# A change to a kernel

A Trainium2 kernel in raw Bass. Each change is traced through the code before it is run; then its result is given, and at the end why.

## The inputs

The reference program's inputs, by name, type and shape:

~~~text
x: float32 [2, 64, 64, 128]
L0_conv_w_qkv: float32 [128, 384]
L0_conv_pos_emb_h: float32 [127, 32]
L0_conv_pos_emb_w: float32 [127, 32]
L1_conv_w_in: float32 [128, 512]
L1_conv_conv_w: float32 [3, 3, 1, 256]
L1_conv_conv_b: float32 [256]
L1_conv_w_xproj: float32 [256, 40]
L1_conv_w_dt: float32 [8, 256]
L1_conv_b_dt: float32 [256]
L1_conv_A_log: float32 [256, 16]
L1_conv_D_param: float32 [256]
L1_conv_ln_w: float32 [256]
L1_conv_ln_b: float32 [256]
L1_conv_w_out: float32 [256, 128]
L2_attn_w_query: float32 [128, 128]
L2_attn_w_key: float32 [128, 128]
L2_attn_w_value: float32 [128, 128]
L2_ffn_sigma: float32 [16]
L2_ffn_phi: float32 [4096, 16]
L2_ffn_M_u: float32 [4, 3, 128, 128]
L2_ffn_M_phi_plus: float32 [4, 16, 128, 128]
L2_ffn_M_phi_minus: float32 [4, 16, 128, 128]
L2_ffn_log_weights: float32 [4]
L2_ffn_gumbel: float32 [4]
L3_attn_Wk: float32 [8, 64, 128]
L3_attn_Wq: float32 [8, 64, 128]
L3_attn_Wv: float32 [8, 128, 128]
L3_ffn_router_w: float32 [128, 8]
L3_ffn_router_b: float32 [8]
L3_ffn_expert_w: float32 [8, 128, 128]
L3_ffn_expert_b: float32 [8, 128]
~~~

## The kernel

This version passes the check below. Parts that the changes do not touch are left out, as marked.

~~~python
from contextlib import ExitStack
import concourse.bass as bass
from concourse import mybir
F32 = mybir.dt.float32
F32R = mybir.dt.float32r
ALU = mybir.AluOpType
ACT = mybir.ActivationFunctionType
AX = mybir.AxisListType
P = 128
BATCH = 2
SIDE = 64
L = SIDE * SIDE
TOK = BATCH * L
TW = 512
NT = TOK // TW
NTB = L // TW
KT = L // P
class Mem:
# ... lines 19 to 32 left out
    def sb(self, name, shape, dtype=F32):
        return self.stack.enter_context(self.nc.sbuf_tensor(f"{self.stage}_{name}", shape, dtype))
    def ps(self, name, shape, dtype=F32):
        return self.stack.enter_context(self.nc.psum_tensor(f"{self.stage}_ps_{name}", shape, dtype))
    def sem(self, name):
        self.held.append(self.stack.enter_context(self.nc.semaphore(f"{self.stage}_sem_{name}")))
        return self.held[-1]
# ... lines 40 to 43 left out
        self.eng, self.sem, self.n = eng, sem, 0
# ... lines 45 to 49 left out
    def link(self, ins):
        self.step(ins)
        self.done()
# ... lines 53 to 56 left out
        xs = m.sb("x", [P, TOK])
# ... lines 58 to 143 left out
        xs, xc, sq = m.sb("x", [P, TOK]), m.sb("centred", [P, TOK]), m.sb("square", [P, TOK])
        cm, ident = m.sb("channel_mean", [P, P]), m.sb("ident", [P, P])
# ... lines 146 to 238 left out
        cm, ident = m.sb("channel_mean", [P, P]), m.sb("ident", [P, P])
# ... lines 240 to 323 left out
                normalise(t)
def bias_attention(nc, stage, xn, att, w_heads, emb_h, emb_w, cells_in, ident_in, sums, inverses):
# ... lines 326 to 364 stand in the diff
    with Mem(nc, stage) as m:
# ... lines 366 to 392 stand in the diff
        emptied, summed, inverted, divided = m.sem("emptied"), m.sem("summed"), m.sem("inverted"), m.sem("divided")
        sum_out, sum_in, inverse_out, inverse_in, stored = (
            m.sem(n) for n in ("sum_out", "sum_in", "inverse_out", "inverse_in", "stored"))
        block = m.block()
        def f(ap):
            return ap.bitcast(F32)
        def scored_at(row, i): return row * KT + (i + 1 + 2 * KT)
        def expd_at(row, i): return row * KT + (i + 5)
        def weighed_at(row, i): return row * KT + (i + 1 + SLOTS)
# ... lines 402 to 406 left out
        def wait_probs_free(eng, row, i):
            if i % SLOTS == DVE_SLOT:
                eng.wait_ge(low_dve, row * ON_DVE + (i // SLOTS + 1))
            else:
                eng.wait_ge(low_pool, row * ON_POOL + (pool_tiles_before(i) + 1))
        @block.sync
        def _(sp):
            for dst, src in ((raw_eh, emb_h), (raw_ew, emb_w), (ident, ident_in), (xs, cells_in)):
                sp.dma_start(dst[:], src).then_inc(const, 16)
# ... lines 416 to 444 stand in the diff
                sp.dma_start(sums, dn[2 * D:2 * D + 1, :]).then_inc(sum_out, 16)
                sp.wait_ge(sum_out, row * 16 + 16)
                sp.dma_start(col[:, :], sums.rearrange("a (p c) -> (a p) c", c=QT)).then_inc(sum_in, 16)
            def spread_inverses(row):
                sp.wait_ge(inverted, row + 1)
                sp.dma_start(inverses.rearrange("a (p c) -> (a p) c", c=QT), rc[:, :]).then_inc(inverse_out, 16)
                sp.wait_ge(inverse_out, row * 16 + 16)
                sp.dma_start(wide[:, :], inverses.to_broadcast((D, TW))).then_inc(inverse_in, 16)
            def store(row):
                it, j = row // NTB, row % NTB
# ... lines 455 to 461 stand in the diff
                copy_rows(it, 0)
# ... lines 463 to 470 stand in the diff
                        store(row0 + j - 1)
                    if j == 1:
# ... lines 473 to 483 left out
            sp.wait_ge(stored, 16 * ITS * NTB)
        @block.tensor
        def _(pe):
# ... lines 487 to 493 stand in the diff
                pe.wait_ge(split, it * SPLITS + (off * SPLITS + splits(n)))
            def job(it, off, n):
# ... lines 496 to 504 left out
                if n == 0:
                    pe.wait_ge(w_in, it * 16 + (off * 16 + 16))
                    pe.wait_ge(image_in, it * 16 + (off * 16 + 16))
                o = ps[:, place[n], :]
# ... lines 509 to 522 stand in the diff
                n = number["v", half]
                if k == 0:
                    made(it, off, before[n] + 1)
# ... lines 526 to 544 stand in the diff
                    at = slice(j * TW + k * P, j * TW + (k + 1) * P)
                    ins = pe.matmul(ps[:, TURNED, k * SIDE:(k + 1) * SIDE], r32[:, at], ident[0:SIDE, 0:SIDE], start=True, stop=True)
# ... lines 547 to 552 left out
            def score(it, j, i):
                row, slot = it * NTB + j, j % 2
                if i == 0:
                    pe.wait_ge(ql_in[slot], it * (QL_LOADS * NTB // 2) + ((j // 2 + 1) * QL_LOADS + 1))
                pe.wait_ge(expd, expd_at(row, i - 2 if i < 2 else i - 3))
                o, keys, queries = ps[:, i % 3, :], slice(i * P, (i + 1) * P), slice(j * TW, (j + 1) * TW)
                one, two, q_side = km[:, keys], k2[:, keys], qm[:, queries]
                if j == NTB - 1:
# ... lines 561 to 567 stand in the diff
                pe.matmul(o, two, ql[:, slot, i // (KT // GROUPS), :], start=False, stop=True).then_inc(scored, 1)
            def weigh(it, j, i):
# ... lines 570 to 578 left out
            def begin(it, off, i):
                for n, (tile, kind, t) in enumerate(plan):
                    if tile == i and kind != "v":
                        job(it, off, n)
# ... lines 583 to 599 stand in the diff
                        if i == READY:
                            turn(row + 1)
                    if i + 2 < KT:
# ... lines 603 to 609 stand in the diff
                    elif j:
                        weigh(it, j - 1, KT + i - LAG)
# ... lines 612 to 639 stand in the diff
            def take(it, off, n):
                kind, t = jobs[n]
# ... lines 642 to 660 stand in the diff
                    t0 = t * KT // 2
                    ins = act.activation(vv[:, t0:t0 + KT // 2, 0:D], bank.rearrange("p (t d) -> p t d", d=D), ACT.Copy)
                ins.then_inc(copied, 1)
            def exponentials(row, i):
                act.wait_ge(scored, scored_at(row, i))
                wait_probs_free(act, row, i)
                act.activation(pt[:, i % SLOTS, :], ps[:, i % 3, :], ACT.Exp)
                act.wait_ge(weighed, weighed_at(row, i - SLOTS))
                act.activation(ph[:, i % SLOTS, :], ps[:, i % 3, :], ACT.Exp).then_inc(expd, 1)
# ... lines 670 to 699 stand in the diff
            dve.sem_inc(emptied, 2)
            dve.sem_inc(divided, 1)
            dve.sem_inc(max_taken, 2)
            dve.sem_inc(shifted, 1)
            for s in ql_in:
# ... lines 705 to 722 stand in the diff
                dve.wait_ge(weighed, weighed_at(row, KT - 1))
                if row:
# ... lines 725 to 735 left out
            def divide_last(row):
                dve.wait_ge(inverse_in, 16 * (row + 1))
                dve.wait_ge(emptied, row + 3)
# ... lines 739 to 751 stand in the diff
                dve.tensor_reduce(mx[:, :], mx64[:, :, :], AX.X, ALU.max).then_inc(max_ok, 1)
            def shift(row):
                j = row % NTB
                dve.wait_ge(turned, row + 1)
# ... lines 756 to 762 stand in the diff
                dve.wait_ge(expd, expd_at(row, i))
                dve.wait_ge(weighed, weighed_at(row, i - SLOTS))
                dve.tensor_tensor(pl[:, slot, :], pt[:, slot, :], f(ph[:, slot, :]), ALU.subtract).then_inc(low_dve, 1)
            def split_job(it, kind, t):
# ... lines 767 to 793 stand in the diff
                    step(*at)
            in_order(head(0, lambda tile: tile))
            for it in range(ITS):
                for j in range(NTB):
                    row = it * NTB + j
                    work = [(i + 1.6, take_low, row, i) for i in range(DVE_SLOT, KT, SLOTS)]
# ... lines 800 to 806 stand in the diff
                        work += head(it + 1, lambda tile: tile)
                    in_order(work)
# ... lines 809 to 811 left out
INNER_TILES, STATES, RANK, DIRS = 2, 16, 8, 4
SPAN, STEPS, HALF = 64, 63, 32
SPANS = (L - 1) // STEPS
def scan_order(image, direction):
    part, (step, _), base = list(image.ap[0]), image.ap[1], image.offset
# ... lines 817 to 823 left out
def mamba_prepare(nc, stage, xn, u_img, delta, du_t, b_t, c_windows, w_in, conv_w, conv_b, w_x, w_dt, b_dt, ident_in):
# ... lines 825 to 828 left out
    PIECE = 2 * TW
    PIECES = L // PIECE
    last = NTB - 1
    plan = []
# ... lines 833 to 853 left out
    number = {job: n for n, job in enumerate(plan)}
# ... lines 855 to 858 left out
        kind, b, ct, t = job
# ... lines 860 to 869 left out
    with Mem(nc, stage) as m:
        xs, wi = m.sb("xn", [P, L]), m.sb("w_in", [P, INNER_TILES * P])
        cw, cb, bd = m.sb("conv_w", [P, INNER_TILES, 9]), m.sb("conv_b", [P, INNER_TILES]), m.sb("b_dt", [P, INNER_TILES])
        wx, ident = m.sb("w_x", [P, INNER_TILES, 2 * STATES + RANK]), m.sb("ident", [P, P])
# ... lines 874 to 882 left out
        high, low = m.sb("delta_u_high", [P, 4, TW], F32R), m.sb("delta_u_low", [P, 4, TW], F32R)
        cv = m.sb("convolution", [P, 2, TW])
        ps = m.ps("all", [P, 8, TW])
# ... lines 886 to 928 left out
        def _(pe):
# ... lines 930 to 948 left out
            for n, job in enumerate(plan):
# ... lines 950 to 954 left out
                cols, bank = slice(t * TW, (t + 1) * TW), ps[:, n % 8, :]
# ... lines 956 to 976 left out
        def _(act):
            def take_logs(b, ct):
                for piece in range(PIECES):
                    cols = slice(piece * PIECE, (piece + 1) * PIECE)
# ... lines 981 to 1128 left out
    GROUPS = BATCH * SPANS * INNER_TILES
    UNITS = GROUPS * DIRS
    X, H, CH, STAT = 3, 12, 3, 3
    PAIRS_PER_IMAGE = (SPANS + 1) // 2
    PAIRS = BATCH * PAIRS_PER_IMAGE
# ... lines 1134 to 1142 left out
        first = pair % PAIRS_PER_IMAGE * 2
        return pair // PAIRS_PER_IMAGE, first, min(2, SPANS - first)
    def units_of(pair):
        b, first, count = spans_of(pair)
# ... lines 1147 to 1154 left out
        rows = m.sb("b_rows", [P, 2, 2, ROW_SETS, STATES])
        diag = m.sb("b_diagonals", [P, 2, 2, STATES * HALF], F32R)
        ones, ident = m.sb("steps", [P, HALF]), m.sb("ident", [P, P])
# ... lines 1158 to 1164 left out
        const, held, exp_a, a_ok, zeroed = (m.sem(n) for n in ("const", "held", "exp_a", "a_ok", "zeroed"))
# ... lines 1166 to 1169 left out
        diag_ok, decay_ok, driven, led, scanned, weighed, summed, y_taken = (m.sem(n) for n in (
            "diag_ok", "decay_ok", "driven", "led", "scanned", "weighed", "summed", "y_taken"))
# ... lines 1172 to 1362 left out
        part = m.sb("direction", [P, RING, L])
# ... lines 1364 to 1369 left out
        mean, ident, epst = m.sb("inner_mean", [P, P]), m.sb("ident", [P, P]), m.sb("eps", [P, 1])
# ... lines 1371 to 1373 left out
        const, own, eps_ok = m.sem("const"), m.sem("own"), m.sem("eps_ok")
# ... lines 1375 to 1583 left out
    SCALE = float(P) ** -0.5
    QT, KC = TW // P, L // TW
    UNITS = QT * KC
    BLOCKS = BATCH * NTB
    JOBS = 3 * NTB
    SLOTS, LAG = 8, 4
# ... lines 1590 to 1594 left out
        xs = m.sb("xn", [P, L])
        w = m.sb("w", [P, 3, P])
        ident, ones = m.sb("ident", [P, P]), m.sb("ones", [P, 1])
        basis, turned_k, mix = m.sb("basis", [P, P]), m.sb("k_in_basis", [P, P]), m.sb("q_to_k", [P, P])
        qh, ql = m.sb("q_high", [P, L], F32R), m.sb("q_low", [P, L], F32R)
# ... lines 1600 to 1602 left out
        mx8, mx = m.sb("max_chunks", [P, QT, KC]), m.sb("max", [P, QT])
        pt = m.sb("probs", [P, SLOTS, TW])
        ph, pl = m.sb("probs_high", [P, SLOTS, TW], F32R), m.sb("probs_low", [P, SLOTS, TW], F32R)
# ... lines 1606 to 1612 left out
        parts = m.sb("m_parts", [P, 2, 2, P], F32R)
        res, o = m.sb("x", [P, 2, TW]), m.sb("out", [P, 2, TW])
        ps = m.ps("all", [P, 8, TW])
        MAX0, OUT0, ACC = 3, 5, 7
        const, ones_ok = m.sem("const"), m.sem("ones_ok")
# ... lines 1618 to 1621 left out
        max_filled, max_taken, max_ok = m.sem("max_filled"), m.sem("max_taken"), m.sem("max_ok")
        turned, shifted = m.sem("turned"), m.sem("shifted")
        scored, expd, rounded, low_ok = m.sem("scored"), m.sem("expd"), m.sem("rounded"), m.sem("low_ok")
        weighed, added = m.sem("weighed"), m.sem("added")
        summed, recip, spread, inverted = m.sem("summed"), m.sem("recip"), m.sem("spread"), m.sem("inverted")
        scaled, done = m.sem("scaled"), m.sem("done")
# ... lines 1628 to 1633 left out
        def f(ap):
            return ap.bitcast(F32)
# ... lines 1636 to 1705 left out
                def max_unit(row, u, head=False):
                    if u == 0:
                        pe.wait_ge(fetched, row + 1)
                    if u == 1:
                        pe.wait_ge(inverted, row + 1 if head else row)
                    if u >= 2:
                        pe.wait_ge(max_taken, row * UNITS + (u - 1))
                    at = slice(u // KC * P, (u // KC + 1) * P)
                    keys = slice(u % KC * TW, (u % KC + 1) * TW)
                    pe.matmul(ps[:, MAX0 + u % 2, :], qn[:, at], kh[:, keys], start=True, stop=True).then_inc(max_filled, 1)
# ... lines 1716 to 1720 left out
                def score(row, queries, i, head=False):
                    if i == 0:
                        pe.wait_ge(shifted, row + 1)
                    if i >= 3:
                        pe.wait_ge(rounded, row * KT + (i - 2))
                    elif i < 2 and not head:
                        pe.wait_ge(rounded, row * KT + (i - 1))
                    bank, keys = ps[:, i % 3, :], slice(i * P, (i + 1) * P)
                    pe.matmul(bank, kh[:, keys], qh[:, queries], start=True, stop=False)
                    pe.matmul(bank, kh[:, keys], ql[:, queries], start=False, stop=False)
                    pe.matmul(bank, kl[:, keys], qh[:, queries], start=False, stop=True).then_inc(scored, 1)
# ... lines 1732 to 1749 left out
                def attend(row, start, slot, head=False, tail=False):
                    queries, following = bass.ds(start, TW), bass.ds(start + TW, TW)
                    for i in range(KT):
                        if i == SUMS_AT and not head:
                            column_sums(row - 1)
                        if i == INVERSE_AT and not head:
                            spread_inverse(row - 1)
                        if not tail:
                            for u in range(units_before(i), units_before(i + 1)):
                                max_unit(row + 1, u)
                            if i == TURN_AT:
                                turn(row + 1)
                        if i + 2 < KT:
                            score(row, queries, i + 2)
                        elif not tail:
                            score(row + 1, following, i + 2 - KT)
                        if i >= LAG:
                            weigh(row, i - LAG, slot)
                        elif not head:
                            weigh(row - 1, KT + i - LAG, 1 - slot)
                    if tail:
                        for i in range(KT - LAG, KT):
                            weigh(row, i, slot)
                        column_sums(row)
                        pe.wait_ge(inverted, row + 1)
                        spread_inverse(row)
# ... lines 1776 to 1969 left out
        xs = kept.sb("xn", [P, BATCH, L + pad])
        layer_norm_kept(nc, stage + "_ln", x, y, xs, pad, channel_mean, ident_in, 1e-5)
        ident, mu, mr = m.sb("ident", [P, P]), m.sb("m_u", [P, 4, TAPS * P]), m.sb("m_range", [P, RANGES, TAPS * P])
# ... lines 1973 to 1976 left out
        shifted, expd = m.sem("shifted"), m.sem("expd")
# ... lines 1978 to 1981 left out
        GROUPS = SIDE // SLOTS_EACH
# ... lines 1983 to 2069 left out
    JOBS = 4 + 2 * QUADS
    with Mem(nc, stage) as m:
        first, second = m.sb("first", [P, 2, P]), m.sb("second", [P, 2, 32, P])
        ph, pm = m.sb("phi", [SIDE, SIDE, FILTERS]), m.sb("phi_midway", [P, FILTERS, SIDE])
        mid = m.sb("midway", [P, P, P])
        ps = m.ps("all", [P, 8, TW])
# ... lines 2076 to 2149 left out
    SETS, UNITS = FILTERS, 2 * FILTERS
    PAIRS = FILTERS // 2
    PER = 4
    SLOTS, RING = 4, 6
# ... lines 2154 to 2171 left out
        ps = m.ps("all", [P, SLOTS, PER, 2, P])
# ... lines 2173 to 2291 left out
    FIRST, TURN, SECOND, JOBS = 0, 2 * BINS, 2 * BINS + QUADS, 2 * BINS + QUADS + SIDE // 4
    with Mem(nc, stage) as m:
        first = m.sb("first", [P, 2, BINS, 2, P])
        second, masked = m.sb("second", [P, 2, 2, 32, 2]), m.sb("second_masked", [P, 2, 2, 32, 2])
        ident = m.sb("ident", [P, P])
        mid = m.sb("midway", [P, 2, 2, 32, P])
        ps = m.ps("all", [P, 8, TW])
# ... lines 2299 to 2303 left out
        half = BINS // 2
# ... lines 2305 to 2381 left out
def norm_kept(nc, stage, xs, xc, cm, ident, eps, loads=()):
# ... lines 2383 to 2467 left out
def linear_attention(nc, stage, xs, res, ident, wks, wqs, wvs):
    H, KQ = 8, 64
# ... lines 2470 to 2542 left out
def experts(nc, stage, xs, res, out, ident, rw, rb, ew, rank, expert_b):
    E, BLK = 8, TOK // P
    GROUP = P // E
    ON_VECTOR = 4
    PAIRS = BLK // 2
    with Mem(nc, stage) as m:
# ... lines 2549 to 2554 left out
        x_part, parts = m.sb("x_part", [P, 2, 2, P]), m.sb("late_experts", [P, 2, E - ON_VECTOR, 2, P])
# ... lines 2556 to 2560 left out
        logits, gated, shifted, expd, mixed, turned, turned_ok = (
            m.sem(n) for n in ("logits", "gated", "shifted", "expd", "mixed", "turned", "turned_ok"))
# ... lines 2563 to 2603 left out
        def _(act):
# ... lines 2605 to 2607 left out
            for t in range(BLK):
                pair, half = t // 2, t % 2
# ... lines 2610 to 2613 left out
                for e in range(ON_VECTOR, E):
                    act.activation(parts[:, pair % 2, e - ON_VECTOR, half, :], ex_ps[:, t % 2, e * P:(e + 1) * P], ACT.Copy,
                                   scale=gate[:, t, e:e + 1]).then_inc(late_ok, 1)
# ... lines 2617 to 2635 left out
        def _(dve):
# ... lines 2637 to 2665 left out
            for t in range(BLK):
                pair, half = t // 2, t % 2
# ... lines 2668 to 2671 left out
                for e in range(ON_VECTOR):
                    part, weighed = sums[e % 2], ex_ps[:, t % 2, e * P:(e + 1) * P]
# ... lines 2674 to 2683 left out
def tail(nc, stage, xs, out, a):
    H, KQ, E = 8, 64, 8
    with Mem(nc, stage) as keep:
        xc = keep.sb("xn", [P, TOK])
        ident, cm = keep.sb("ident", [P, P]), keep.sb("channel_mean", [P, P])
        wks, wvs, wqs = keep.sb("wk", [P, H * KQ]), keep.sb("wv", [P, H * P]), keep.sb("wq", [KQ, H, P])
        rw, rb, rank = keep.sb("router_w", [P, E]), keep.sb("router_b", [P, E]), keep.sb("rank", [P, E])
        ew = keep.sb("expert_w", [P, E * P])
# ... lines 2692 to 2699 left out
        return nc.dram_tensor(name, shape, F32, kind="Internal").ap()
# ... lines 2701 to 2724 left out
        xs = stream.sb("x", [P, TOK])
# ... lines 2726 to 2734 left out
def layout(i):
# ... lines 2736 to 2738 left out
    side, e32 = np.eye(SIDE, dtype=np.float32), np.eye(32, dtype=np.float32)
    near = np.repeat(np.tile(np.eye(16, dtype=np.float32), (1, 4)), SIDE, 1)
    def rows(v):
# ... lines 2742 to 2749 left out
    slow, fast, slot = np.arange(32), np.arange(SIDE), np.arange(SIDE)
# ... lines 2751 to 2764 left out
    return {
        "x": i["x"].reshape(TOK, P).T,
        "group_mean": np.kron(np.eye(P // 4, dtype=np.float32), np.full((4, 4), 0.25, np.float32)),
# ... lines 2768 to 2774 stand in the diff
        "w_in": i["L1_conv_w_in"][:, :2 * P], "w_gate": i["L1_conv_w_in"][:, 2 * P:], "conv_w": tiles(i["L1_conv_conv_w"].reshape(9, 2 * P).T), "conv_b": i["L1_conv_conv_b"].reshape(2, P).T,
        "w_x": tiles(np.concatenate([w_x[:, 8:40], w_x[:, :8]], 1)), "w_dt": i["L1_conv_w_dt"],
# ... lines 2777 to 2801 left out
~~~

## The check

Each version is built for the chip and then run in the instruction-level simulator with its race detector on. The run must end, and the outputs must be finite and agree with the reference within bounds. A version can fail by a data race, a semaphore race, a deadlock, NaN or inf, wrong values, a read of memory that it has not written, or a refusal by the build. The simulator fills memory that was never written with NaN and refuses most reads of bytes that still belong to an earlier tile. The race detector takes semaphore waits and drains, with what follows from them, as order. Queue order serves between TensorE's matmuls and transposes, except in the row-tile case below; on another engine it does not order a compute instruction's write after an earlier compute instruction's read, whatever the distance. It also counts as data races, when nothing orders them, two engines on one PSUM bank and 32-partition quadrant, reads included; two matmuls from different row tiles of one tiling mode into one bank and quadrant; and two Pool instructions in which different Q7 cores both read or both write the same 16 partitions, the cores being counted from each operand's start partition. A wait on an engine's compute instruction covers its earlier compute instructions. Most reads of SBUF or PSUM bytes last written under another tensor's name are refused, padding included.

## Change 1, to the kernel above

~~~diff
--- before.py
+++ after.py
@@ -326,39 +326,43 @@
     HEADS, D = 4, 32
     SCALE = 1.0 / float(D) ** 0.5
     QT, KC = TW // P, L // TW
-    UNITS = QT * KC
+    HALVES, ROWS_EACH = 2, 16
+    PAIRS = QT * (SIDE // ROWS_EACH)
+    HALF = SIDE // HALVES
     ITS = BATCH * HEADS
     GROUPS, NEAR = 4, 16
     SLOTS, LAG = 8, 3
     DVE_SLOT = 5
     ON_DVE = KT // SLOTS
     ON_POOL = KT - ON_DVE
-    EARLY, READY = 12, 19
-    LAST = slice(L - TW, L)
-    plan = [(0, "q", 0), (0, "q", 1), (1, "q", 2), (2, "q", 3), (2, "q", 4), (3, "q", 5), (4, "q", 6), (4, "q", 7),
-            (5, "k", 7), (6, "k", 0), (6, "h", 0), (7, "h", 1), (7, "h", 2), (8, "h", 3), (8, "k", 1), (9, "h", 4), (9, "h", 5),
-            (10, "h", 6), (10, "h", 7), (11, "w", 0), (11, "w", 1), (12, "w", 2), (12, "k", 2), (13, "w", 3), (13, "w", 4),
-            (14, "w", 5), (15, "w", 6), (15, "w", 7), (16, "k", 3), (18, "k", 4), (22, "k", 5), (26, "k", 6), (27, "v", 0), (KT, "v", 1)]
+    EARLY, READY, FILL = 6, 19, 3
+    ASIDE = 2 * TW
+    LAST = slice(L - ASIDE, L)
+    plan = [(t - 10, "q", t) for t in range(NTB)]
+    plan += [(1, "w", 0), (1, "h", 0), (2, "w", 1), (3, "k", 7), (3, "w", 2), (4, "h", 1), (4, "w", 3), (5, "k", 6), (5, "w", 4),
+             (6, "h", 2), (6, "w", 5), (7, "k", 0), (7, "w", 6), (8, "h", 3), (8, "w", 7), (9, "k", 1), (9, "h", 4), (10, "h", 5),
+             (11, "h", 6), (12, "k", 2), (12, "h", 7), (16, "k", 3), (18, "k", 4), (22, "k", 5), (27, "v", 0), (KT, "v", 1)]
     jobs = [(kind, t) for _, kind, t in plan]
-    place = [(3, 4, 7)[n % 3] if n < 13 else (3, 4, 5, 7)[n % 4] if n < 28 else (5, 7)[n % 2] for n in range(len(plan))]
+    place = [3 + t % 2 if kind == "q" else (3, 4, 7)[n % 3] if tile < 9 else (5, 7)[n % 2] for n, (tile, kind, t) in enumerate(plan)]
     number = {job: n for n, job in enumerate(jobs)}
-    for kind, t, bank in (("k", 5, 5), ("k", 6, 5), ("v", 0, 7), ("v", 1, 5)):
+    for kind, t, bank in (("k", 4, 7), ("k", 5, 5), ("v", 0, 7), ("v", 1, 5)):
         place[number[kind, t]] = bank
     before = [max((k for k in range(n) if place[k] == place[n]), default=None) for n in range(len(plan))]
-    JOBS, SPLITS = len(jobs), sum(kind != "h" for kind, _ in jobs)
-    FIRST_KEYS = (7, 0, 1, 2, 3, 4, 5, 6)
-    FIRST_UNITS = {16: 3, 17: 3, 18: 3, 19: 3, 20: 3, 21: 3, 22: 2, 23: 2, 24: 2, 25: 2, 26: 2, 27: 2, 28: 2}
-    QL_LOADS = 16 * (2 + 2 * GROUPS)
+    JOBS, SPLITS = len(jobs), sum(kind not in ("q", "h") for kind, _ in jobs)
+    FIRST_KEYS = (3, 0, 1, 2)
+    FIRST_PAIRS = {11: 1, 12: 1, 13: 1, 14: 1, 15: 1, 16: 1, 17: 1, 18: 1, 20: 1, 21: 1, 22: 1, 23: 1, 25: 1, 26: 1, 27: 2}
+    QL_LOADS = 16 * (1 + 2 * GROUPS)
     MAX0, OUT0, TURNED = 3, 5, 7
+    TWO, THREE = slice(2 * D, 3 * D), slice(3 * D, 4 * D)
     def splits(n):
-        return sum(kind != "h" for kind, _ in jobs[:n])
-    def units(row_in_head, i):
+        return sum(kind not in ("q", "h") for kind, _ in jobs[:n])
+    def pairs(row_in_head, i):
         part = []
         if row_in_head + 1 < NTB:
-            done, to_do = (EARLY, UNITS - EARLY) if row_in_head else (0, UNITS)
+            done, to_do = (EARLY, PAIRS - EARLY) if row_in_head else (FILL, PAIRS - FILL)
             part += [(row_in_head + 1, done + u) for u in range(to_do) if u * READY // to_do == i]
-        if row_in_head + 2 < NTB and i >= KT - EARLY:
-            part.append((row_in_head + 2, i - (KT - EARLY)))
+        if row_in_head + 2 < NTB and i >= KT - 2 * EARLY and i % 2 == 0:
+            part.append((row_in_head + 2, (i - (KT - 2 * EARLY)) // 2))
         return part
     def pool_tiles_before(i):
         return sum(k % SLOTS != DVE_SLOT for k in range(i))
@@ -366,27 +370,29 @@
         xs = m.sb("xn", [P, L])
         w = m.sb("w", [P, 2 * P + D])
         raw_eh, raw_ew = m.sb("raw_emb_h", [P, 2 * SIDE - 1]), m.sb("raw_emb_w", [P, 2 * SIDE - 1])
-        eh, ew = m.sb("emb_h", [P, 2 * SIDE], F32R), m.sb("emb_w", [P, 2 * SIDE], F32R)
         ident = m.sb("ident", [P, P])
-        km, k2 = m.sb("k_high_and_column", [P, L], F32R), m.sb("k_low_and_cell", [P, L], F32R)
-        q_last, k_last, k2_last = (m.sb(n, [P, TW], F32R) for n in ("q_of_last", "k_high_of_last", "k_low_of_last"))
-        qm, qc = m.sb("q_and_column_bias", [P, L], F32R), m.sb("q_parts", [P, L], F32R)
+        km, k2 = m.sb("k_parts_and_column", [P, L], F32R), m.sb("cell_and_k_high", [P, L], F32R)
+        q_last = m.sb("q_of_last", [P, TW], F32R)
+        k_last, k2_last = (m.sb(n, [P, ASIDE], F32R) for n in ("k_parts_of_last", "k_high_of_last"))
+        qm, qc = m.sb("q_and_column_bias", [P, L], F32R), m.sb("q_low_and_column_low", [P, L], F32R)
         ql = m.sb("q_and_row_bias", [P, 2, GROUPS, TW], F32R)
-        r32 = m.sb("row_bias", [SIDE, L])
+        bias_and_q = m.sb("row_bias_and_q", [P, L])
+        r32, q_raw = bias_and_q[0:SIDE, :], bias_and_q[:, :]
         r1 = m.sb("row_bias_shifted", [SIDE, TW])
         rh, rl = m.sb("row_bias_high", [SIDE, TW], F32R), m.sb("row_bias_low", [SIDE, TW], F32R)
         vv = m.sb("v_parts", [P, KT, P], F32R)
-        mx64, mx = m.sb("max_by_row", [P, QT, SIDE]), m.sb("max", [P, QT])
+        mx2, mx64, mx = m.sb("max_by_half", [P, QT, HALVES, SIDE]), m.sb("max_by_row", [P, QT, SIDE]), m.sb("max", [P, QT])
         pt = m.sb("probs", [P, SLOTS, TW])
         ph, pl = m.sb("probs_high", [P, SLOTS, TW], F32R), m.sb("probs_low", [P, SLOTS, TW], F32R)
         dn, num, o32 = m.sb("weighed", [3 * D, TW]), m.sb("numerator", [D, TW]), m.sb("out", [D, TW])
         col, rc, wide = m.sb("sums", [P, QT]), m.sb("inverse", [P, QT]), m.sb("inverse_wide", [D, TW])
         ps = m.ps("all", [P, 8, TW])
-        const, parts_ok, tables_ok = m.sem("const"), m.sem("parts_ok"), m.sem("tables_ok")
-        image_in, w_in, qm_in, last_in = m.sem("image_in"), m.sem("w_in"), m.sem("qm_in"), m.sem("last_in")
+        const, tables_ok = m.sem("const"), m.sem("tables_ok")
+        image_in, w_in, last_in = m.sem("image_in"), m.sem("w_in"), m.sem("last_in")
         filled, copied, split = m.sem("filled"), m.sem("copied"), m.sem("split")
         max_filled, max_taken, max_ok = m.sem("max_filled"), m.sem("max_taken"), m.sem("max_ok")
         bias_turned, turned, own, shifted = m.sem("bias_turned"), m.sem("turned"), m.sem("own"), m.sem("shifted")
+        high_made = m.sem("high_made")
         ql_in = [m.sem("ql_in0"), m.sem("ql_in1")]
         scored, expd, weighed = m.sem("scored"), m.sem("expd"), m.sem("weighed")
         low_pool, low_dve = m.sem("low_pool"), m.sem("low_dve")
@@ -416,29 +422,30 @@
             sp.wait_ge(tables_ok, 1)
             sp.dma_start(xs[:, :], xn[:, 0:L]).then_inc(image_in, 16)
             sp.dma_start(w[:, :], w_heads[0:P, :]).then_inc(w_in, 16)
-            def copy_q(it):
-                sp.wait_ge(split, it * SPLITS + NTB)
-                sp.dma_start(f(qm[0:D, :]), f(qc[0:D, :])).then_inc(qm_in, 16)
-                sp.dma_start(f(qm[D:2 * D, :]), f(qc[2 * D:3 * D, :])).then_inc(qm_in, 16)
             def copy_last(it):
                 sp.wait_ge(copied, (it + 1) * JOBS)
                 sp.wait_ge(split, (it + 1) * SPLITS)
                 sp.wait_ge(scored, scored_at(it * NTB, -1))
-                for dst, src in ((q_last, qm), (k_last, km), (k2_last, k2)):
+                sp.dma_start(f(q_last[:, :]), f(qm[:, L - TW:L])).then_inc(last_in, 16)
+                for dst, src in ((k_last, km), (k2_last, k2)):
                     sp.dma_start(f(dst[:, :]), f(src[:, LAST])).then_inc(last_in, 16)
             def copy_common(it, j):
                 row, slot, cols = it * NTB + j, j % 2, slice(j * TW, (j + 1) * TW)
                 if j == 0:
                     sp.wait_ge(split, it * SPLITS + splits(number["w", NTB - 1] + 1))
                 sp.wait_ge(scored, scored_at(row, -1 - KT))
-                for rows in (slice(0, D), slice(SIDE, P)):
-                    src = f(qc[rows, cols]).rearrange("p (a t) -> p a t", a=1)
-                    sp.dma_start(f(ql[rows, slot, :, :]), src.to_broadcast((rows.stop - rows.start, GROUPS, TW))).then_inc(ql_in[slot], 16)
+                src = f(qc[D:P, cols]).rearrange("p (a t) -> p a t", a=1)
+                sp.dma_start(f(ql[D:P, slot, :, :]), src.to_broadcast((P - D, GROUPS, TW))).then_inc(ql_in[slot], 16)
             def copy_rows(it, j):
                 row, slot = it * NTB + j, j % 2
-                sp.wait_ge(shifted, row + 2)
-                for g in range(GROUPS):
-                    for first, part in ((D, rh), (D + NEAR, rl)):
+                for first, part in ((0, rh), (NEAR, rl)):
+                    if part is rh:
+                        sp.wait_ge(high_made, row + 1)
+                    elif j:
+                        sp.wait_ge(shifted, row + 2)
+                    else:
+                        break
+                    for g in range(GROUPS):
                         sp.dma_start(f(ql[first:first + NEAR, slot, g, :]), f(part[g * NEAR:(g + 1) * NEAR, :])).then_inc(ql_in[slot], 16)
             def send_sums(row):
                 sp.wait_ge(summed, row + 1)
@@ -455,7 +462,6 @@
                 b, h = it // HEADS, it % HEADS
                 sp.wait_ge(divided, row + 2)
                 sp.dma_start(att[h * D:(h + 1) * D, b * L + j * TW:b * L + (j + 1) * TW], o32[:, :]).then_inc(stored, 16)
-            copy_q(0)
             for it in range(ITS):
                 row0 = it * NTB
                 copy_common(it, 0)
@@ -463,8 +469,6 @@
                 for j in range(NTB):
                     if j + 1 < NTB:
                         copy_common(it, j + 1)
-                    elif it + 1 < ITS:
-                        copy_q(it + 1)
                     if row0 + j >= 1:
                         send_sums(row0 + j - 1)
                         spread_inverses(row0 + j - 1)
@@ -487,7 +491,6 @@
             pe.sem_inc(scored, 2 * KT)
             pe.sem_inc(weighed, SLOTS)
             pe.wait_ge(const, 64)
-            pe.wait_ge(parts_ok, 1)
             pe.wait_ge(tables_ok, 1)
             def made(it, off, n):
                 pe.wait_ge(copied, it * JOBS + (off * JOBS + n))
@@ -509,14 +512,20 @@
                 if kind in ("q", "k"):
                     part = 0 if kind == "q" else 1
                     ins = pe.matmul(o, w[:, part * P:(part + 1) * P], xs[:, t * TW:(t + 1) * TW], start=True, stop=True)
-                else:
+                elif kind == "h":
                     for k in range(8):
                         x = 8 * t + k
-                        if kind == "h":
-                            table, moving = eh, qc[:, x * SIDE:(x + 1) * SIDE]
-                        else:
-                            table, moving = ew, qc[:, :].rearrange("d (x y) -> d y x", y=SIDE)[:, x, :]
-                        ins = pe.matmul(o[0:SIDE, k * SIDE:(k + 1) * SIDE], table[:, SIDE - 1 - x:2 * SIDE - 1 - x], moving, start=True, stop=True)
+                        ins = pe.matmul(o[0:SIDE, k * SIDE:(k + 1) * SIDE], raw_eh[TWO, SIDE - 1 - x:2 * SIDE - 1 - x],
+                                        q_raw[TWO, x * SIDE:(x + 1) * SIDE], start=True, stop=True)
+                else:
+                    by_column = q_raw.rearrange("d (x y) -> d y x", y=SIDE)
+                    for k in range(8):
+                        y = 8 * t + k
+                        for rows, first, out in ((THREE, SIDE - 1 - y, D), (TWO, SIDE - 1 - y + HALF, 3 * D)):
+                            pe.matmul(o[out:out + HALF, k * SIDE:(k + 1) * SIDE], raw_ew[rows, first:first + HALF], by_column[rows, y, :],
+                                      start=True, stop=True)
+                    for rows, out in ((TWO, 0), (THREE, 2 * D)):
+                        ins = pe.matmul(o[out:out + D, :], ident[rows, rows], by_column[rows, 8 * t:8 * t + 8, :], start=True, stop=True)
                 ins.then_inc(filled, 1)
             def project_v(it, off, t):
                 half, k = t // (KT // 2), t % (KT // 2)
@@ -526,19 +535,20 @@
                 ins = pe.matmul(ps[:, place[n], k * D:(k + 1) * D], xs[:, t * P:(t + 1) * P], w[:, 2 * P:2 * P + D], start=True, stop=True)
                 if k == KT // 2 - 1:
                     ins.then_inc(filled, 1)
-            def max_unit(row, j, u):
-                pe.wait_ge(max_taken, row * UNITS + (u + 1))
-                at, keys = slice(j * TW + u // KC * P, j * TW + (u // KC + 1) * P), slice(u % KC * TW, (u % KC + 1) * TW)
-                pe.matmul(ps[:, MAX0 + u % 2, :], qm[:, at], km[:, keys], start=True, stop=True).then_inc(max_filled, 1)
-            def first_unit(it, off, u):
-                chunk = FIRST_KEYS[u // QT]
-                if u == 0:
-                    pe.wait_ge(qm_in, it * 32 + (off * 32 + 32))
-                if u % QT == 0:
-                    made(it, off, max(number["w", NTB - 1], number["k", chunk]) + 1)
-                pe.wait_ge(max_taken, it * (NTB * UNITS) + (off * NTB * UNITS + u + 1))
-                at, keys = slice(u % QT * P, (u % QT + 1) * P), slice(chunk * TW, (chunk + 1) * TW)
-                pe.matmul(ps[:, MAX0 + u % 2, :], qm[:, at], km[:, keys], start=True, stop=True).then_inc(max_filled, 1)
+            def both_halves(at, chunk):
+                rows = slice(chunk * ROWS_EACH, (chunk + 1) * ROWS_EACH)
+                low, high = (k.rearrange("p (x y) -> p x y", y=SIDE) for k in (km[0:SIDE, :], k2[SIDE:P, :]))
+                pe.matmul(ps[:, MAX0, :], qm[0:SIDE, at], low[:, rows, 0:HALF], start=True, stop=True)
+                pe.matmul(ps[:, MAX0 + 1, :], qm[SIDE:P, at], high[:, rows, HALF:SIDE], start=True, stop=True).then_inc(max_filled, 1)
+            def max_pair(row, j, p):
+                pe.wait_ge(max_taken, row * (2 * PAIRS) + (2 * p + 2))
+                both_halves(slice(j * TW + p // QT * P, j * TW + (p // QT + 1) * P), p % QT)
+            def first_pair(it, off, p):
+                chunk = FIRST_KEYS[p // QT]
+                if p % QT == 0:
+                    made(it, off, max(number["w", NTB - 1], number["k", 2 * chunk], number["k", 2 * chunk + 1]) + 1)
+                pe.wait_ge(max_taken, it * (NTB * 2 * PAIRS) + (off * NTB * 2 * PAIRS + 2 * p + 2))
+                both_halves(slice(p % QT * P, (p % QT + 1) * P), chunk)
             def turn_bias(row, j):
                 pe.wait_ge(shifted, row + 1)
                 for k in range(QT):
@@ -561,7 +571,7 @@
                     if i == 0:
                         pe.wait_ge(last_in, it * 48 + 48)
                     q_side = q_last[:, :]
-                    if i >= KT - TW // P:
+                    if i >= KT - ASIDE // P:
                         keys = slice(i * P - LAST.start, (i + 1) * P - LAST.start)
                         one, two = k_last[:, keys], k2_last[:, keys]
                 pe.matmul(o, one, q_side, start=True, stop=False)
@@ -583,17 +593,17 @@
                 if 20 <= i < 28:
                     for t in range(2):
                         project_v(it, off, 2 * (i - 20) + t)
-                first = sum(count for tile, count in FIRST_UNITS.items() if tile < i)
-                for u in range(first, first + FIRST_UNITS.get(i, 0)):
-                    first_unit(it, off, u)
+                first = sum(count for tile, count in FIRST_PAIRS.items() if tile < i)
+                for p in range(first, first + FIRST_PAIRS.get(i, 0)):
+                    first_pair(it, off, p)
                 if i == 28:
                     made(it, off, number["v", 0] + 1)
                     turn_bias(it * NTB + off * NTB, 0)
             def attend(it, j, following):
                 row = it * NTB + j
                 for i in range(KT):
-                    for block_of, u in units(j, i):
-                        max_unit(it * NTB + block_of, block_of, u)
+                    for block_of, p in pairs(j, i):
+                        max_pair(it * NTB + block_of, block_of, p)
                     if j + 1 < NTB:
                         if i == 4:
                             turn_bias(row + 1, j + 1)
@@ -603,7 +613,9 @@
                         score(it, j, i + 2)
                     elif j + 1 < NTB:
                         score(it, j + 1, i + 2 - KT)
-                    if following:
+                    if following == 1:
+                        begin(it, 1, i - KT)
+                    if following == 2:
                         begin(it, 1, i)
                     if i >= LAG:
                         weigh(it, j, i - LAG)
@@ -612,28 +624,24 @@
                 if j == NTB - 1:
                     for i in range(KT - LAG, KT):
                         weigh(it, j, i)
-                    if following:
+                    if following == 2:
                         start(it, 1)
             def start(it, off):
                 row = it * NTB + off * NTB
                 turn(row)
                 for t in range(KT // 2, KT):
                     project_v(it, off, t)
-                made(it, off, number["k", 6] + 1)
-                if off:
-                    for i in range(2):
-                        score(it + 1, 0, i)
-                else:
-                    for i in range(2):
-                        score(it, 0, i)
-            for i in range(KT):
+                made(it, off, number["k", 5] + 1)
+                for p in range(FILL):
+                    max_pair(row + 1, 1, p)
+                for i in range(2):
+                    score(it + off, 0, i)
+            for i in range(-KT, KT):
                 begin(0, 0, i)
             start(0, 0)
-            with pe.Fori(0, ITS - 1) as it:
+            for it in range(ITS):
                 for j in range(NTB):
-                    attend(it, j, j == NTB - 1)
-            for j in range(NTB):
-                attend(ITS - 1, j, False)
+                    attend(it, j, max(0, j + 3 - NTB) if it + 1 < ITS else 0)
         @block.scalar
         def _(act):
             act.sem_inc(expd, 4)
@@ -642,19 +650,14 @@
                 cols, bank = slice(t * TW, (t + 1) * TW), ps[:, place[n], :]
                 act.wait_ge(filled, it * JOBS + (off * JOBS + n + 1))
                 if kind == "q":
-                    if off and t == 0:
-                        for s in ql_in:
-                            act.wait_ge(s, it * (QL_LOADS * NTB // 2) + (QL_LOADS * NTB // 2 + 1))
-                    ins = act.activation(qc[:, cols], bank, ACT.Copy)
+                    ins = act.activation(q_raw[SIDE:P, cols], bank[SIDE:P, :], ACT.Copy)
                 elif kind == "k":
-                    ins = act.activation(km[0:SIDE, cols], bank[0:SIDE, :], ACT.Copy, scale=SCALE)
+                    ins = act.activation(km[0:D, cols], bank[0:D, :], ACT.Copy, scale=SCALE)
                 elif kind == "h":
-                    if off and t == 0:
-                        act.wait_ge(shifted, it * NTB + (NTB + 1))
                     ins = act.activation(r32[:, cols], bank[0:SIDE, :], ACT.Copy)
                 elif kind == "w":
-                    dst = qm[SIDE:P, :].rearrange("p (x y) -> p y x", y=SIDE)[:, 8 * t:8 * t + 8, :]
-                    ins = act.activation(dst, bank[0:SIDE, :].rearrange("p (y x) -> p y x", x=SIDE), ACT.Copy)
+                    dst = qm[:, :].rearrange("p (x y) -> p y x", y=SIDE)[:, 8 * t:8 * t + 8, :]
+                    ins = act.activation(dst, bank.rearrange("p (y x) -> p y x", x=SIDE), ACT.Copy)
                 else:
                     if off:
                         act.wait_ge(weighed, weighed_at(it * NTB + (NTB - 1), KT // 2 - 1 if t == 0 else KT - 1))
@@ -670,30 +673,44 @@
             def block_of(row):
                 for i in range(KT):
                     exponentials(row, i)
-            for n in range(JOBS):
+            def copy_low_rows(it, off):
+                act.wait_ge(shifted, it * NTB + (off * NTB + 2))
+                for g in range(GROUPS):
+                    act.dma_start(f(ql[NEAR:D, 0, g, :]), f(rl[g * NEAR:(g + 1) * NEAR, :])).then_inc(ql_in[0], 16)
+            for n in range(JOBS - 1):
                 take(0, 0, n)
+            copy_low_rows(0, 0)
+            take(0, 0, JOBS - 1)
             with act.Fori(0, ITS - 1) as it:
-                with act.Fori(0, NTB - 1) as j:
+                for j in range(NTB - 2):
                     block_of(it * NTB + j)
+                for i in range(KT):
+                    exponentials(it * NTB + (NTB - 2), i)
+                    for n, (tile, kind, t) in enumerate(plan):
+                        if tile == i - 1 - KT:
+                            take(it, 1, n)
                 for i in range(KT):
                     exponentials(it * NTB + (NTB - 1), i)
                     for n, (tile, kind, t) in enumerate(plan):
                         if tile == i - 1:
                             take(it, 1, n)
+                copy_low_rows(it, 1)
                 take(it, 1, number["v", 1])
-            with act.Fori((ITS - 1) * NTB, ITS * NTB) as row:
-                block_of(row)
+            for j in range(NTB):
+                block_of((ITS - 1) * NTB + j)
         @block.gpsimd
         def _(pool):
             pool.sem_inc(low_pool, SLOTS - 1)
-            with pool.Fori(0, ITS * NTB) as row:
-                for i in range(KT):
-                    if i % SLOTS == DVE_SLOT:
-                        continue
-                    slot = i % SLOTS
-                    pool.wait_ge(expd, expd_at(row, i))
-                    pool.wait_ge(weighed, weighed_at(row, i - SLOTS))
-                    pool.tensor_tensor(pl[:, slot, :], pt[:, slot, :], f(ph[:, slot, :]), ALU.subtract).then_inc(low_pool, 1)
+            with pool.Fori(0, ITS) as it:
+                for j in range(NTB):
+                    row = it * NTB + j
+                    for i in range(KT):
+                        if i % SLOTS == DVE_SLOT:
+                            continue
+                        slot = i % SLOTS
+                        pool.wait_ge(expd, expd_at(row, i))
+                        pool.wait_ge(weighed, weighed_at(row, i - SLOTS))
+                        pool.tensor_tensor(pl[:, slot, :], pt[:, slot, :], f(ph[:, slot, :]), ALU.subtract).then_inc(low_pool, 1)
         @block.vector
         def _(dve):
             dve.sem_inc(low_dve, 1)
@@ -705,18 +722,10 @@
                 dve.sem_inc(s, 1)
             dve.memset(f(vv[:, :, 2 * D:P]), 1.0)
             dve.wait_ge(const, 64)
-            for raw, parts in ((raw_eh, eh), (raw_ew, ew)):
-                ins = dve.tensor_copy(parts[:, 0:2 * SIDE - 1], raw[:, :])
-                ins.then_inc(parts_ok, 1)
-            dve.wait_ge(parts_ok, 2)
-            for raw, parts in ((raw_eh, eh), (raw_ew, ew)):
-                for first in (D, 3 * D):
-                    rows = slice(first, first + D)
-                    ins = dve.tensor_tensor(parts[rows, 0:2 * SIDE - 1], raw[rows, :], f(parts[rows, 0:2 * SIDE - 1]), ALU.subtract)
-            ins.then_inc(parts_ok, 1)
-            dve.tensor_copy(k2[D:2 * D, :], xs[D:2 * D, :])
-            dve.tensor_copy(k2[SIDE:P, :], xs[SIDE:P, :])
-            dve.tensor_copy(km[SIDE:P, :], xs[SIDE:P, :]).then_inc(tables_ok, 1)
+            dve.tensor_copy(k2[0:SIDE, :], xs[0:SIDE, :])
+            dve.tensor_copy(k2[3 * D:P, :], xs[3 * D:P, :])
+            dve.tensor_copy(km[D:SIDE, :], xs[D:SIDE, :])
+            dve.tensor_copy(km[3 * D:P, :], xs[3 * D:P, :]).then_inc(tables_ok, 1)
             chain = Chain(dve, own)
             def divide_first(row):
                 o = ps[:, OUT0 + row % 2, :]
@@ -739,13 +748,15 @@
                 if row:
                     dve.wait_ge(stored, 16 * row)
                 dve.tensor_tensor(o32[:, :], num[:, :], wide[:, :], ALU.mult).then_inc(divided, 1)
-            def reduce_unit(row, u):
-                dve.wait_ge(max_filled, row * UNITS + (u + 1))
-                tile, chunk = (u // KC, u % KC) if row % NTB else (u % QT, FIRST_KEYS[u // QT])
-                dst = mx64[:, tile, chunk * (TW // SIDE):(chunk + 1) * (TW // SIDE)]
-                dve.tensor_reduce(dst, ps[:, MAX0 + u % 2, :].rearrange("p (x y) -> p x y", y=SIDE), AX.X, ALU.max).then_inc(max_taken, 1)
+            def reduce_half(row, p, half):
+                if half == 0:
+                    dve.wait_ge(max_filled, row * PAIRS + (p + 1))
+                tile, chunk = (p // QT, p % QT) if row % NTB else (p % QT, FIRST_KEYS[p // QT])
+                dst = mx2[:, tile, half, chunk * ROWS_EACH:(chunk + 1) * ROWS_EACH]
+                dve.tensor_reduce(dst, ps[:, MAX0 + half, :].rearrange("p (x y) -> p x y", y=HALF), AX.X, ALU.max).then_inc(max_taken, 1)
             def take_maxima(row):
-                dve.wait_ge(max_taken, row * UNITS + UNITS + 2)
+                dve.wait_ge(max_taken, row * (2 * PAIRS) + (2 * PAIRS + 2))
+                chain.link(dve.tensor_tensor(mx64[:, :, :], mx2[:, :, 0, :], mx2[:, :, 1, :], ALU.max))
                 dve.wait_ge(bias_turned, row + 1)
                 turned_bias = ps[:, TURNED, 0:QT * SIDE].rearrange("p (t x) -> p t x", x=SIDE)
                 chain.link(dve.tensor_tensor(mx64[:, :, :], mx64[:, :, :], turned_bias, ALU.add))
@@ -756,7 +767,8 @@
                 chain.link(dve.tensor_tensor(r1[:, :], r32[:, j * TW:(j + 1) * TW], ps[0:SIDE, TURNED, :], ALU.subtract))
                 if row:
                     dve.wait_ge(ql_in[(row - 1) % 2], ((row - 1) // 2 + 1) * QL_LOADS + 1)
-                chain.link(dve.tensor_copy(rh[:, :], r1[:, :]))
+                dve.tensor_copy(rh[:, :], r1[:, :]).then_inc(high_made, 1)
+                dve.wait_ge(high_made, row + 1)
                 dve.tensor_tensor(rl[:, :], r1[:, :], f(rh[:, :]), ALU.subtract).then_inc(shifted, 1)
             def take_low(row, i):
                 slot = i % SLOTS
@@ -767,27 +779,26 @@
                 n = number[kind, t]
                 cols, bank = slice(t * TW, (t + 1) * TW), ps[:, place[n], :]
                 dve.wait_ge(copied, it * JOBS + (n + 1))
-                if kind == "q":
-                    ins = dve.tensor_tensor(qc[SIDE:P, cols], bank[SIDE:P, :], f(qc[SIDE:P, cols]), ALU.subtract)
-                elif kind == "k":
-                    ins = dve.scalar_tensor_tensor(k2[0:D, cols], bank[0:D, :], SCALE, f(km[0:D, cols]), ALU.mult, ALU.subtract)
+                if kind == "k":
+                    chain.link(dve.tensor_copy(k2[TWO, cols], f(km[0:D, cols])))
+                    ins = dve.scalar_tensor_tensor(km[TWO, cols], bank[TWO, :], SCALE, f(k2[TWO, cols]), ALU.mult, ALU.subtract)
                 elif kind == "w":
-                    if t == 0:
-                        dve.wait_ge(qm_in, it * 32 + 32)
-                    low, high = (q[SIDE:P, :].rearrange("p (x y) -> p y x", y=SIDE)[:, 8 * t:8 * t + 8, :] for q in (qc, qm))
-                    ins = dve.tensor_tensor(low, bank[0:SIDE, :].rearrange("p (y x) -> p y x", x=SIDE), f(high), ALU.subtract)
+                    low, high = (q[:, :].rearrange("p (x y) -> p y x", y=SIDE)[:, 8 * t:8 * t + 8, :] for q in (qc, qm))
+                    ins = dve.tensor_tensor(low, bank.rearrange("p (y x) -> p y x", x=SIDE), f(high), ALU.subtract)
                 else:
                     t0 = t * KT // 2
                     ins = dve.tensor_tensor(vv[:, t0:t0 + KT // 2, D:2 * D], bank.rearrange("p (t d) -> p t d", d=D),
                                             f(vv[:, t0:t0 + KT // 2, 0:D]), ALU.subtract)
                 ins.then_inc(split, 1)
             def head(it, tile_of_job):
-                work = [(tile_of_job(tile) + 1.5 + n / 100, split_job, it, kind, t) for n, (tile, kind, t) in enumerate(plan) if kind != "h"]
-                u = 0
-                for tile, count in FIRST_UNITS.items():
+                work = [(tile_of_job(tile) + 1.5 + n / 100, split_job, it, kind, t) for n, (tile, kind, t) in enumerate(plan) if kind not in ("q", "h")]
+                p = 0
+                for tile, count in FIRST_PAIRS.items():
                     for k in range(count):
-                        work.append((tile_of_job(tile) + 1 + k / 10, reduce_unit, it * NTB, u))
-                        u += 1
+                        work += [(tile_of_job(tile) + 1 + k / 10 + half / 100, reduce_half, it * NTB, p, half) for half in range(HALVES)]
+                        p += 1
+                for p in range(FILL):
+                    work += [(tile_of_job(KT + 0.6 + p / 100 + half / 1000), reduce_half, it * NTB + 1, p, half) for half in range(HALVES)]
                 return work + [(tile_of_job(29.5), take_maxima, it * NTB), (tile_of_job(KT + 0.5), shift, it * NTB)]
             def in_order(work):
                 for _, step, *at in sorted(work, key=lambda part: part[0]):
@@ -800,7 +811,8 @@
                     if row:
                         work += [(3.3, divide_first, row - 1), (11.3, invert, row - 1), (16.3, divide_last, row - 1)]
                     for i in range(KT):
-                        work += [(i + 0.8 + 0.05 * k, reduce_unit, it * NTB + block_of, u) for k, (block_of, u) in enumerate(units(j, i))]
+                        work += [(i + 0.8 + 0.05 * k + half / 100, reduce_half, it * NTB + block_of, p, half)
+                                 for k, (block_of, p) in enumerate(pairs(j, i)) for half in range(HALVES)]
                     if j + 1 < NTB:
                         work += [(READY + 0.1, take_maxima, row + 1), (READY + 0.3, shift, row + 1)]
                     elif it + 1 < ITS:
@@ -2768,7 +2780,7 @@
         "channel_mean": np.full((P, P), 1 / P, np.float32),
         "inner_mean": np.full((P, P), 1 / (INNER_TILES * P), np.float32),
         "ident": eye, "basis": basis.astype(np.float32),
-        "cells": np.concatenate([np.zeros((32, L), np.float32), near, near, np.tile(side, (1, SIDE))], 0),
+        "cells": np.concatenate([near, near, np.tile(side[:32], (1, SIDE)), np.zeros((32, L), np.float32), np.tile(side[32:], (1, SIDE))], 0),
         "steps": np.tile(e32, (4, 1)),
         "rank4": rows(np.arange(4, 0, -1).astype(np.float32)), "rank8": rows(np.arange(8, 0, -1).astype(np.float32)),
         "w_heads": np.concatenate(heads, 0), "emb_h": np.tile(i["L0_conv_pos_emb_h"].T, (4, 1)), "emb_w": np.tile(i["L0_conv_pos_emb_w"].T, (4, 1)),
~~~

### Trace

1. The hunks, in order.
- Constants and plan: `PAIRS` = 4·4 = 16, `HALF` = 32, q jobs at tiles -10 to -3, new `place`, `QL_LOADS` = 144, `LAST` = 1024 columns.
- Buffers: `eh`, `ew` go; `bias_and_q`, `mx2`, wider `k_last`/`k2_last`, `high_made` come.
- SP: `copy_q` goes; `copy_common` moves rows 32–127; `copy_rows` skips `rl` at j=0.
- PE: "h"/"w" from fp32 tables, `both_halves` into banks 3 and 4, q jobs in row 6, `FILL` pairs, unrolled heads.
- ACT: new destinations, `copy_low_rows`, two `ql_in`/`shifted` waits removed. Pool: loop reshaped.
- DVE: table copies, `reduce_half`, `take_maxima`, `shift`, `split_job`, `head`.
- Host: `cells` reordered.

2. Do the operand rows still multiply to the same scores? `cells` is near 0–15, near 16–31, `side[:32]` 32–63, zeros, `side[32:]` 96–127. `km` becomes k-high, side-low, k-low, side-high; `qm` is q, column bias, q, column bias. `k2` is near, near, side-low, k-high, side-high; `ql` is rh, rl, column-low, q-low, column-low. Each product pairs correctly. The k-low line reads `bank[TWO, :]`, so w's k columns must repeat q's layout there; the `heads` lines are left out. The visible 128-column k projection is consistent with that, no more.

3. Are "w" and "h" legal? Slice `first + HALF` peaks at 63+32+32 = 127, the width of `raw_ew`. Operands are fp32 on both sides, starting at partition 64 or 96. In one bank: TWO feeds quadrants 3 and 0, THREE feeds 1 and 2. No quadrant receives two row tiles. `both_halves` puts row tile 0 in bank 3 and row tile 64 in bank 4. The PSUM page's warning about two row tiles concerns one bank and quadrant, so neither case meets it.

4. Plan numbering: q 0–7, w0 8, h0 9, w1 10, k7 11, …, k6 15, k0 19, w6 20, h3 21, w7 22, k1 23, h4 24, h5 25, h6 26, k2 27, h7 28, k3 29, k4 30, k5 31, v0 32, v1 33. Banks 3, 4, 7 serve n=8–22; then 7 and 5. The first pair at tile 11 calls `made` with w7+1 = 23, so all copies and splits out of banks 3 and 4 precede it.

5. Do q jobs in row 6 hit maxima in banks 3/4? `pairs(6, i)` has 10 units, the last at 9·19//10 = 17, and nothing for row 8. The turn at i=19 uses the maxima, and `take_maxima` awaits `row * 32 + 34`; the body of `turn` is left out, but it transposes that result. q0 comes at i=22. Bank 5 starts at n=24, tile 9; n=23 before it waits for splits through w6, key 8.7, later on DVE than `divide_first` at 3.3. Bank 7's first use, tile 1 of row 7, follows score(row 7, 0), whose `ql_in` wait follows `shift`.

6. Are the removed ACT waits needed? `r32` h0 is written after its `filled`, whose matmul follows score(row 7, 0). That score waited for `ql_in[1]`, which includes the rl loads gated by `shifted`. So the old reader is finished. `qc` is likewise read by `copy_common(7)` before that wait. `qm` is rewritten only after `last_in` was awaited by the same score. q jobs write rows 64–127 of `bias_and_q`, apart from `r32`, after PE's old readers.

7. `km` under row 7: k7 and k6 lie in columns 3072–4095, covered by `k_last`. k0 at tile 7 follows scores to 9; k3 (keys 12–15) at 16 follows scores to 18; k5 (20–23) at 22 follows score 24. `filled` comes from a later PE instruction, and the TensorE page has matmuls complete in program order. These writes are ordered.

8. `ql_in` arithmetic: one common load, four rh, four rl gives 9·16 = 144. At j=0 SP breaks before rl and ACT supplies four. Waits are 145, 289, with the initial 1. j=2's loads need all of row 0 scored, hence after the 145 wait; partial counts cannot satisfy it. ACT's slot-0 write comes after row 7's `scored`, so row 6's reads are past.

9. Can `copy_low_rows` deadlock? For it=0 it needs `shifted` 2, from `shift(0)` at key 32.5, which needs `turn(0)`; PE issues that before project_v 16–31. v1 follows on ACT, then its split at 33.83. FILL pairs need `max_taken` 32·(row+1)+2p+2: row 0 gives 32, the initial 2 admits p=0; p=1 follows its reduces at 32.6, already beyond `shift`. SP's rh waits on `high_made` row+1, set by that same shift. For it=1 the wait is 10 = 1+9. The chain moves.

10. PE/ACT at bank reuse: n=25 at tile 10 awaits k1, copied by ACT at i=10 after score 10, and split at 10.73; no DVE entry before it needs later PE work. v0 at 20 awaits k4's split, 19.8. `turn_bias` at 28 awaits v0's split, 28.82; last first-pair reduce is 28.11. Nothing circular appears.

11. Same-engine DVE order: the `mx2` read is linked before reduces from 20.8 overwrite it, and `take_maxima` awaits all 32 halves. The next `mx64` write follows `turned`, after `max_ok`. In `shift`, rl's subtract awaits `high_made`; rh and rl are rewritten after `ql_in`. In "k", `chain.link` orders the k2 copy before its reader. Only one input there is SBUF, so the two-quadrant hazard does not arise.

12. Space, bytes per partition: xs 16384, w 1152, raw 1016, ident 512, km/k2 32768, lasts 10240, qm/qc 32768, ql 16384, bias 16384, r1/rh/rl 6144, vv 16384, maxima 3088, probs 49152, dn/num/o32 6144, col/rc 32, wide 2048. Sum 210600. The SBUF page leaves about 208 KiB = 212992. About 2.3 KiB remains, if nothing else is held.

13. First writes: `qm`, `qc` get all 128 rows from w; `km` and `k2` all rows from tables and k jobs; `ql` rows 0–127 from four sources. `mx2` gets 4×4×2 blocks per row. `FIRST_PAIRS` sums to 16.

14. No fault survives. The riskiest new access is ACT's early writing of the next head's `qm`/`r32` without its own waits; `pe.wait_ge(last_in, it * 48 + 48)` and the `ql_in` wait in `score` close it. Remaining doubt: hidden k layout, the tight space and 3-D matmul operands. A pass is forecast.

Verdict before the run: it passes the check (chance of passing: 77 in 100).

### Result

The version passed the check. It also gave the right result on a Trainium2 chip.

## Why change 1 passed

A near version failed with a data race:

~~~text
PsumBankConflict: PSUM bank conflict (core 0): PE WRITE(l0_ps_all) and the earlier Activation READ(l0_ps_all) both use PSUM bank 3, partitions 0-31, and nothing orders them: the earlier instruction is Activation instruction #27 and engine PE is only synchronized with Activation instructions through #26.
Prior Instruction I-20574 : ACT Activation wait:S[l0_sem_filled]>=25 out=[dt.float32@l0_row_bias_and_q_set+2048:[[4096, 64], [1, 512]]] in=[dt.float32@l0_ps_all_set+1536:[[4096, 64], [1, 512]], 0, 1, 0] func=ActivationFunctionType.Copy  update:S[l0_sem_copied]++1
[cut]
~~~

From that version to this one:

~~~diff
--- before.py
+++ after.py
@@ -344,5 +344,5 @@
              (11, "h", 6), (12, "k", 2), (12, "h", 7), (16, "k", 3), (18, "k", 4), (22, "k", 5), (27, "v", 0), (KT, "v", 1)]
     jobs = [(kind, t) for _, kind, t in plan]
-    place = [3 + t % 2 if kind == "q" else (3, 4, 7)[n % 3] if tile < 10 else (5, 7)[n % 2] for n, (tile, kind, t) in enumerate(plan)]
+    place = [3 + t % 2 if kind == "q" else (3, 4, 7)[n % 3] if tile < 9 else (5, 7)[n % 2] for n, (tile, kind, t) in enumerate(plan)]
     number = {job: n for n, job in enumerate(jobs)}
     for kind, t, bank in (("k", 4, 7), ("k", 5, 5), ("v", 0, 7), ("v", 1, 5)):
~~~

The easiest place to break is banks 3 and 4, shared by projection jobs and maxima. `both_halves` writes `ps[:, MAX0, :]` and `ps[:, MAX0 + 1, :]`, and `first_pair` at p=0 waits `made` for 23, so jobs up to n=22 (w7).

With `tile < 9`, the jobs n=8 to 22 rotate over banks 3, 4 and 7. The last in bank 3 is n=21 (h3) and the last in bank 4 is n=22; from n=23 the jobs use 7 and 5. The wait for 23 copies therefore covers every ACT read of both banks.

With `tile < 10`, n=24 (h4, tile 9) falls in bank 3, since 24 % 3 = 0. The message fits: `filled` >= 25 is n=24, output offset 2048 is t=4 and input offset 1536 is bank 3. PE was ordered only through Activation #26, likely n=23, which n=25 awaits before reusing bank 7. Nothing orders h4's copy before the PE write, likely the first pair at tile 11; the message cuts off before naming that instruction.

The rule is from the message and the check: two engines on one bank and quadrant must be ordered, reads included. The PSUM page of the Trainium skill states the same collision for the chip. The near version on a chip: not run.

The trace in hindsight. Step 4 decided it: it placed "Banks 3, 4, 7" at n=8 to 22 and set the first pair's wait at 23, which is exactly the margin the near version lost. Step 14 named ACT's early writes as the riskiest access instead, though the near version's run points to the bank change. Step 2 rested on the left-out `heads` lines for the repeated q and k columns; the right values in the result support that layout. Step 10's reuse of `before` in `job` rested on left-out lines too. The result also settles the doubts of step 14: the space fits and the 3-D matmul operands were accepted.

To carry over. When a change moves jobs among PSUM banks that another phase also uses, find the last job in each shared bank and check that the waits or drains ahead of that phase's first write, with what follows from them, cover its copy and its split.
